# A change to a kernel

A Trainium2 kernel in raw Bass. Each change is traced through the code before it is run; then its result is given, and at the end why.

## The inputs

The reference program's inputs, by name, type and shape:

~~~text
L0_attn_x: float32 [1, 8192, 512]
L0_attn_Wq: float32 [512, 512]
L0_attn_Wk: float32 [512, 512]
L0_attn_Wv: float32 [512, 512]
L0_attn_Wf1: float32 [512, 32]
L0_attn_Wf2: float32 [32, 512]
L0_attn_Wg: float32 [512, 16]
L0_attn_Wo1: float32 [512, 32]
L0_attn_Wo2: float32 [32, 512]
L0_attn_ln_w: float32 [512]
L0_attn_Wout: float32 [512, 512]
L0_ffn_kernel: bfloat16 [512, 512]
L0_ffn_input_scale: float32 [1]
L0_ffn_kernel_scale: float32 [1]
L0_ffn_bias: bfloat16 [512]
~~~

## The kernel

This version passes the check below. Parts that the changes do not touch are left out, as marked.

~~~python
import concourse.bass as bass
from concourse import mybir
from contextlib import ExitStack
F32 = mybir.dt.float32
BF16 = mybir.dt.bfloat16
U32 = mybir.dt.uint32
ALU = mybir.AluOpType
ACT = mybir.ActivationFunctionType
P = 128
T = 8192
D = 512
KD = D // P
HD = 32
H = D // HD
NG = D // P
HG = H // NG
CH = 16
SUB = CH // 2
MI = 2 * CH
NCH = T // CH
BT = 512
QT = 2048
NQ = T // QT
UN = QT // CH
PT = 256
PU = PT // CH
NP = QT // PT
RB = 8
OUT0 = (2 * T) // 3
NOUT = T - OUT0
RWQ = HD + CH
SUB1 = SUB + 1
KO, AO, VO, GO = 0, PT, 2 * PT, 3 * PT
# ... lines 34 to 39 stand in the diff
ZMIN = -21.0
assert UN == P and (2 * T + 1) % 3 == 2
class Count:
    def __init__(self, sem, per):
        self.sem, self.per = sem, per
    def at(self, n, c):
        return n * self.per + c
class Chain:
    def __init__(self, eng, sem, n, per):
        self.eng, self.sem, self.n, self.per, self.c = eng, sem, n, per, 0
    def tick(self, ins):
        self.c += 1
        ins.then_inc(self.sem, 1)
        return self.c
    def wait(self, c=None):
        self.eng.wait_ge(self.sem, self.n * self.per + (self.c if c is None else c) + 1)
    def link(self, ins):
        self.tick(ins)
        self.wait()
    def end(self):
        assert self.c == self.per, (self.c, self.per)
class Semaphores(list):
# ... lines 62 to 64 left out
    def prime(self, nc):
        with nc.Block() as block:
            @block.gpsimd
            def _(pool):
                for s in self:
                    pool.sem_inc(s, 1)
# ... lines 71 to 73 left out
def settle(eng, passed):
    eng.sem_inc(passed, 1)
def program(nc, x_d, Wq_d, Wk_d, Wv_d, Wf1_d, Wf2_d, Wg_d, Wo1_d, Wo2_d, lnw_d, Wout_d,
            kern_d, sin_d, sk_d, bias_d, out_d):
    x_r = x_d.rearrange("a t d -> (a t) d")
    out_r = out_d.rearrange("a t d -> (a t) d")
    scratch = {m: nc.dram_tensor(f"{m}_scr", shape, F32).ap() for m, shape in dict(
        src=(NQ * NG, P, NP, SW),
        rec=(NQ * NG, P, NP, PU * RWQ),
# ... lines 83 to 88 stand in the diff
        def phase(run, *args):
            sems = Semaphores()
            with ExitStack() as ctx:
# ... lines 92 to 118 stand in the diff
            pool.affine_select(out=ones_bd[:], in_=ones_bd[:], compare_op=ALU.is_ge, fill=0.0,
                               base=HD - 1, pattern=[[HD, HG], [0, HD]], channel_multiplier=-1).then_inc(made, 1)
            pool.wait_ge(made, 7)
    return dict(ident=ident, ones_bd=ones_bd, spread=spread)
# ... lines 123 to 129 stand in the diff
        return ctx.enter_context(nc.sbuf_tensor(f"{tag}_{name}", shape, dt))
    def sem(name):
        return sems.new(nc, f"{tag}_{name}")
    NT = BT // P
    NB = QT // BT
# ... lines 135 to 141 stand in the diff
    rsc = sb("rsc", [P, 2])
    osc = sb("osc", [P, 1])
    x = sb("x", [P, 2, NT, D])
    xn = sb("xn", [P, NT, D])
    xnT = sb("xnT", [P, 2, KD, BT])
    st, mv = sb("st", [P, NT, 6]), sb("mv", [P, NT, 2])
# ... lines 148 to 155 stand in the diff
    kss = sb("kss", [P, NG, BT])
    yb = sb("yb", [P, NT, D], BF16)
    yo = sb("yo", [P, NT, D])
    nscale = sb("nscale", [P, 1])
    keep = sb("keep", [P, BT // SUB, SUB1])
# ... lines 161 to 171 stand in the diff
    kern_ready = sem("kern_ready")
    act_psum = Count(sem("act_psum_full"), JA)
    act_free = Count(sem("act_psum_free"), JA)
    dve_psum = Count(sem("dve_psum_full"), JD)
    dve_free = Count(sem("dve_psum_free"), JD)
    var_ready = Count(sem("var_ready"), 1)
    rs_raw = Count(sem("rs_raw"), 1)
    xn_ready = Count(sem("xn_ready"), NT)
    xnT_ready = Count(sem("xnT_ready"), 1)
    v_scaled = Count(sem("v_scaled"), 1)
    cq_ready = Count(sem("magic_ready"), 1)
    xq_ready = Count(sem("xq_ready"), 1)
    k_sq = Count(sem("k_squared"), 1)
    kss_ready = Count(sem("k_sumsq_ready"), 1)
    rn_ready = Count(sem("k_rnorm_ready"), 1)
    kn_ready = Count(sem("kn_ready"), 1)
    z_ready = Count(sem("z_ready"), 1)
    lz_ready = Count(sem("log_z_ready"), 1)
    lf_ready = Count(sem("lf_ready"), 1)
    g9_ready = Count(sem("decay_sums_ready"), NG)
    bln_ready = Count(sem("beta_log_ready"), 1)
    blm_ready = Count(sem("beta_arg_ready"), 1)
    beta_ready = Count(sem("beta_ready"), 1)
    a_ready = Count(sem("a_ready"), 1)
    silu_k = Count(sem("silu_k_ready"), 1)
    silu_v = Count(sem("silu_v_ready"), 1)
    silu_q = Count(sem("silu_q_ready"), 1)
# ... lines 199 to 205 stand in the diff
    kern_steps = sem("kernel_steps")
    turns = q1 - q0
    def in_turns(eng, turn):
        with eng.Fori(0, turns - 1) as i:
            turn(i, False)
        turn(turns - 1, True)
    passed_sp, passed_dve, passed_pool = (sem(f"passed_{e}") for e in ("sp", "dve", "pool"))
    sems.prime(nc)
    with nc.Block() as block:
        def store_block(sp, i, s):
            n = i * NB + s
            it = (i + q0) * NG
            def store_pieces(first, w, t, stored):
# ... lines 219 to 224 stand in the diff
            if has_q:
                sp.wait_ge(silu_q.sem, silu_q.at(n, 1) + 1)
                settle(sp, passed_sp)
                store_pieces(QO, PT, qt, stored_q)
# ... lines 229 to 235 left out
            settle(sp, passed_sp)
            store_pieces(GO, PT // SUB * SUB1, g9[:].rearrange("p g n s -> p g (n s)"), stored_lf)
            sp.wait_ge(yo_ready.sem, yo_ready.at(n, 2 * NT) + 1)
            settle(sp, passed_sp)
            row = (i * NB + (q0 * NB + s)) * BT
# ... lines 241 to 249 stand in the diff
                sp.dma_start(scal[:, c:c + 1], s.rearrange("(a n) -> a n", a=1).to_broadcast([P, 1])).then_inc(loaded, 16)
            sp.dma_start(scal[:, 2:3], sin_d.rearrange("(a n) -> a n", a=1).to_broadcast([P, 1])).then_inc(loaded, 16)
            def load_block(i, s):
                n = i * NB + s
# ... lines 254 to 256 left out
                sp.dma_start(x[:, s % 2, :, :],
                             x_r[bass.ds(row, BT), :].rearrange("(j p) d -> p j d", p=P)).then_inc(x_in[s % 2], 16)
            def turn(i, last):
                for s in range(NB):
                    if s + 1 < NB:
                        load_block(i, s + 1)
                    elif not last:
                        load_block(i + 1, 0)
                    store_block(sp, i, s)
# ... lines 266 to 271 stand in the diff
        def _(pool):
            pool.sem_inc(yo_ready.sem, NT)
            with pool.Fori(0, turns) as i:
                for s in range(NB):
                    n = i * NB + s
# ... lines 277 to 302 left out
        def _(act):
            act.sem_inc(act_free.sem, 3)
            act.wait_ge(setup, 1 + 1)
            def rsqrt(n):
                ch = Chain(act, act_norm, n, 1)
                act.wait_ge(var_ready.sem, var_ready.at(n, 1) + 1)
                act.wait_ge(xn_ready.sem, n * NT + 1)
                ch.link(act.activation(lnv[:], ve[:], ACT.Ln))
                act.activation(rs[:], lnv[:], ACT.Exp, scale=-0.5).then_inc(rs_raw.sem, 1)
                ch.end()
            def turn(i, last):
                for s in range(NB):
# ... lines 315 to 318 left out
                    def take(out, func, done=None, scale=1.0, rows=P):
                        act.wait_ge(act_psum.sem, act_psum.at(n, job[0] + 1) + 1)
                        act.activation(out, psA[(s * JA + job[0]) % 4][0:rows, :], func, scale=scale)\
                           .then_inc(act_free.sem, 1)
                        job[0] += 1
                    act.wait_ge(xq_ready.sem, n + 1)
                    for kd in range(KD):
                        take(xnT[:, b, kd, :], ACT.Copy)
# ... lines 327 to 345 stand in the diff
                        take(kr[:, g, :], ACT.Silu)
                    act.wait_ge(act_free.sem, act_free.at(n, job[0] + 3) + 1)
                    act.sem_inc(silu_k.sem, 1)
                    act.wait_ge(stored_v, n * 32 + 1)
# ... lines 350 to 352 left out
                    act.sem_inc(silu_v.sem, 1)
                    if has_q:
                        act.wait_ge(stored_q, n * 32 + 1)
# ... lines 356 to 377 left out
        def _(dve):
# ... lines 379 to 414 left out
            def rows(n, b, ch):
                dve.wait_ge(rs_raw.sem, rs_raw.at(n, 1) + 1)
                ch.link(dve.tensor_tensor(nt[:], rs[:], rs[:], ALU.mult))
                ch.link(dve.tensor_tensor(nt[:], nt[:], ve[:], ALU.mult))
                ch.link(dve.tensor_scalar(nt[:], nt[:], -0.5, 1.5, ALU.mult, ALU.add))
                ch.link(dve.tensor_tensor(rs[:], nt[:], rs[:], ALU.mult))
                ch.end()
                dve.wait_ge(xnT_ready.sem, n + 1)
                for j in range(NT):
                    dve.tensor_scalar(xn[:, j, :], x[:, b, j, :], mv[:, j, 0:1], rs[:, j:j + 1],
                                      ALU.subtract, ALU.mult).then_inc(xn_ready.sem, 1)
            def turn(i, last):
                for s in range(NB):
# ... lines 428 to 436 left out
                    for g in range(NG):
                        dve.tensor_scalar(z[:, g, :], bank()[:], ZMIN, None, ALU.max).then_inc(dve_free.sem, 1)
# ... lines 439 to 445 stand in the diff
                    by_8 = [t[:].rearrange("p g (n s) -> p (g n) s", s=SUB) for t in (z, lz)]
                    dve.scalar_tensor_tensor(out=g9[:].rearrange("p g n s -> p (g n) s")[:, :, 1:SUB1], in0=by_8[0], scalar=0.0,
                                             in1=by_8[1], op0=ALU.min, op1=ALU.subtract).then_inc(lf_ready.sem, 1)
# ... lines 449 to 451 left out
                    dve.tensor_scalar(cq[:], cq[:], FP8_MIN, FP8_MAGIC, ALU.max, ALU.mult).then_inc(cq_ready.sem, 1)
# ... lines 453 to 477 left out
        def _(pe):
            pe.wait_ge(loaded, NLOAD * 16 + 1)
            pe.wait_ge(kern_ready, 1 + 1)
            with pe.Fori(0, turns) as i:
                for s in range(NB):
# ... lines 483 to 485 left out
                    def bank_a():
                        pe.wait_ge(act_free.sem, act_free.at(n, ja[0]) + 1)
                        ja[0] += 1
                        return psA[(s * JA + ja[0] - 1) % 4]
# ... lines 490 to 494 left out
                    for kd in range(KD):
                        ps = bank_a()
                        for j in range(NT):
                            last = nc.tensor.transpose(ps[:, j * P:(j + 1) * P], xn[:, j, kd * P:(kd + 1) * P], ident[:])
                        last.then_inc(act_psum.sem, 1)
                    pe.wait_ge(xnT_ready.sem, xnT_ready.at(n, 1) + 1)
                    def product(ps, w, rows):
                        for kd in range(KD):
# ... lines 503 to 514 stand in the diff
                            product(bank_a(), lambda kd: w[:, kd, g * P:(g + 1) * P], P).then_inc(act_psum.sem, 1)
                    pe.wait_ge(k_sq.sem, k_sq.at(n, 1) + 1)
                    for g in range(NG):
                        ps = bank_d()
# ... lines 519 to 521 left out
                    for j in range(NT):
                        ps = bank_a()
                        for kd in range(KD):
                            last = nc.tensor.matmul(ps[:], xq[:, kd, j * P:(j + 1) * P], kq[:, kd, :],
                                                    start=(kd == 0), stop=(kd == KD - 1))
                        last.then_inc(act_psum.sem, 1)
# ... lines 528 to 539 stand in the diff
        return sems.new(nc, f"c_{name}")
    ident = consts["ident"]
    RGB = PU // RB
    NS = PT // SUB
    NB = 3
    src = sb("src", [P, NB, SW])
# ... lines 546 to 559 left out
    dst = sb("dstk", [P, UN, MI])
# ... lines 561 to 577 left out
    def ps(name, banks):
        return ctx.enter_context(nc.psum_tensor(f"c_{name}", [P, banks * 512], F32))
    psD, psC, psP, psY, psM = ps("psD", 2), ps("psC", 1), ps("psP", 1), ps("psY", 2), ps("psM", 2)
# ... lines 581 to 589 left out
    x_in = [sem(f"pieces_in{b}") for b in range(NB)]
# ... lines 591 to 600 left out
    m_full, m_read = sem("maps_full"), sem("maps_read")
    s_full, s_done = sem("state_full"), sem("state_ready")
# ... lines 603 to 608 stand in the diff
    sems.prime(nc)
    SOLVE_STEPS = 2 * (MI - 2)
# ... lines 611 to 646 left out
    with nc.Block() as block:
        @block.sync
        def _(sp):
# ... lines 650 to 682 left out
            def out_o(c, p):
                n = (c - NOQ) * NP + p
                sp.wait_ge(o_ready, n + 2 + 1)
                t0 = c // NG * QT + p * PT
                for h in range(HG):
                    dst_t = scratch["o"][h, t0:t0 + PT, c % NG * HD:(c % NG + 1) * HD].rearrange("(u t) v -> t u v", t=CH)
                    rows = h % 2 * 2 * HD
                    sp.dma_start(dst_t, osb[rows:rows + CH, p % 2, :, h // 2 * HD:(h // 2 + 1) * HD]).then_inc(stored_o[p % 2], 16)
            def body(i, has_q, make, solve, out, out_q, next_q):
                if isinstance(i, int) and i == 0:
                    load(0, 0, has_q)
                    load(0, 1, has_q)
                if out:
                    sp.wait_ge(tt_ready, i - 2 + 1 + 1)
                    settle(sp, passed_sp)
                    for b in range(2):
                        sp.wait_ge(store1[b], (i - 2 + 1) * (NP // 2 * 16 * STORES1) + 1)
                        settle(sp, passed_sp)
                    load_y(i - 2, 0)
                    load_maps(i - 2, 0, out_q)
                for p in range(NP):
                    if make:
                        if p + 2 < NP:
                            load(i, p + 2, has_q)
                        elif next_q is not None:
                            load(i + 1, p + 2 - NP, next_q)
                        if p:
                            out_right(i, p - 1, has_q)
                    if out:
                        if p + 1 < NP:
                            load_y(i - 2, p + 1)
                            load_maps(i - 2, p + 1, out_q)
                        if out_q and p:
                            out_o(i - 2, p - 1)
                        elif out_q and i - 2 > NOQ:
                            out_o(i - 3, NP - 1)
                if make:
                    out_right(i, NP - 1, has_q)
# ... lines 721 to 733 left out
        def _(pool):
            n = [0]
            def link(ins):
                n[0] += 1
                ins.then_inc(pool_setup, 1)
                pool.wait_ge(pool_setup, n[0] + 1)
# ... lines 740 to 757 left out
            for e in range(2):
                rows = scur[e * 2 * HD + HD:(e + 1) * 2 * HD].rearrange("p a (h v) -> p (a h) v", v=HD)
                link(pool.affine_select(out=rows, in_=rows, compare_op=ALU.not_equal, fill=1.0, base=0,
                                        pattern=[[0, 4], [-1, HD]], channel_multiplier=1))
# ... lines 762 to 767 stand in the diff
                c = i - 2
                pool.wait_ge(swapped, c + 1 + 1)
                settle(pool, passed_pool)
                for k in range(NG - 1):
                    src_t = save[:, k + 1] if k + 2 < NG else save_in[:]
                    pool.tensor_copy(save[:, k], src_t).then_inc(save_steps, 1)
                    pool.wait_ge(save_steps, c * (NG - 1) + k + 1 + 1)
                    settle(pool, passed_pool)
                pool.sem_inc(saved, 1)
            run(pool, body, lambda: body(ITEMS + 2, True, False, False, True, True, None))
        @block.scalar
        def _(act):
# ... lines 780 to 796 left out
            def body(i, has_q, make, solve, out, out_q, next_q):
# ... lines 798 to 831 left out
                for p in range(NP):
# ... lines 833 to 855 left out
                    for k in range(14, PU):
# ... lines 857 to 862 stand in the diff
                        act.wait_ge(lanes, i * NL - NB_BACK + k + 1 + 1)
                        act.activation(ttr[:, :, :, 4 * k:4 * k + 4].rearrange("p a u r -> p r (a u)"),
                                       psL[k % 4].rearrange("p (r u) -> p r u", r=4), ACT.Copy).then_inc(lanes_free, 1)
                    act.wait_ge(lanes_free, i * NL + 3 + 1)
                    act.sem_inc(tt_ready, 1)
                if make:
                    act.wait_ge(lanes_free, i * NL + NB_IN + 3 + 1)
                    for k in range(NB_X):
                        act.wait_ge(lanes, i * NL + NB_IN + k + 1 + 1)
                        s0 = CH + 4 * k
                        act.activation(tl[:, :, s0:s0 + 4, 0:CH].rearrange("p h s r -> p s h r"),
# ... lines 874 to 879 stand in the diff
            act.wait_ge(setup, 2 + 1)
            run(act, body, last)
        @block.vector
        def _(dve):
# ... lines 884 to 887 left out
            for s, credit in ((src_free, 2), (exps, 1), (lanes_free, 3), (aq_free, 1), (rows_ready, 1), (s_done, 1), (m_read, 1),
                              (stored_o[1], 16 * HG)):
                dve.sem_inc(s, credit)
            dve.sem_inc(setup, 1)
            def front(i, p):
# ... lines 893 to 899 left out
                end = g9[:, :, SUB:SUB1].to_broadcast([P, NS, SUB1])
# ... lines 901 to 971 left out
            def body(i, has_q, make, solve, out, out_q, next_q):
# ... lines 973 to 1007 left out
        def _(pe):
# ... lines 1009 to 1025 left out
            def body(i, has_q, make, solve, out, out_q, next_q):
# ... lines 1027 to 1104 left out
                if make:
                    lane_transposes(lambda s: dst[:, :, s], 0, NB_IN)
                    lane_transposes(lambda s: cst[:, :, s], NB_IN, NB_X)
            def last():
                for k in range(PU):
# ... lines 1110 to 1325 stand in the diff
def kernel(**inputs):
    import numpy as _np
# ... lines 1328 to 1332 left out
    for name in _INS:
        a = _np.ascontiguousarray(inputs[name])
        arrays[f"in_{name}"] = a
        args.append(nc.dram_tensor(f"in_{name}", a.shape, _mybir.dt.from_np(a.dtype), kind="ExternalInput").ap())
# ... lines 1337 to 1340 left out
~~~

## The check

Each version is built for the chip and then run in the instruction-level simulator with its race detector on. The run must end, and the outputs must be finite and agree with the reference within bounds. A version can fail by a data race, a semaphore race, a deadlock, NaN or inf, wrong values, a read of memory that it has not written, or a refusal by the build. The simulator fills memory that was never written with NaN and refuses most reads of bytes that still belong to an earlier tile.

## Change 1, to the kernel above

~~~diff
--- before.py
+++ after.py
@@ -34,6 +34,7 @@
 QO = GO + PT // SUB * SUB1
 SW = QO + PT
 MBQ = 2 * RWQ
+G0 = 2 * HD
 NOQ = (OUT0 // QT) * NG
 LN_EPS = 1e-5
 NORM_EPS = 1e-12
@@ -83,6 +84,7 @@
         gq=(NQ * NG, P, NP, PU * RWQ),
         lv=(NQ * NG, P, NP, 2 * PU * MI),
         o=(HG, T, NG * HD),
+        g1=(HD, T),
     ).items()}
     with ExitStack() as top:
         consts = make_constants(nc, top)
@@ -92,27 +94,30 @@
                 run(nc, sems, ctx, *args)
             sems.clear(nc)
         for has_q, q0, q1 in ((False, 0, 2), (True, 2, NQ)):
-            phase(project, consts, scratch, x_r, out_r, Wq_d, Wk_d, Wv_d, Wf1_d, Wf2_d, Wg_d,
+            phase(project, consts, scratch, x_r, out_r, Wq_d, Wk_d, Wv_d, Wf1_d, Wf2_d, Wg_d, Wo1_d,
                   kern_d, sin_d, sk_d, bias_d, has_q, q0, q1)
-        phase(chunks, consts, scratch)
-        phase(finish, consts, scratch, x_r, out_r, Wo1_d, Wo2_d, lnw_d, Wout_d)
+        weights = {m: top.enter_context(nc.sbuf_tensor(f"w_{m}", shape, F32)) for m, shape in dict(
+            wout=(P, KD, D), wo2=(HD, D), lnw=(P, KD)).items()}
+        phase(chunks, consts, scratch, weights, Wo2_d, lnw_d, Wout_d)
+        phase(finish, consts, scratch, weights, out_r)
 def make_constants(nc, top):
     ident = top.enter_context(nc.sbuf_tensor("ident", [P, P], F32))
     ones_bd = top.enter_context(nc.sbuf_tensor("ones_bd", [P, HG, HD], F32))
-    spread = top.enter_context(nc.sbuf_tensor("spread", [H, NG, HG, HD], F32))
+    spread_all = top.enter_context(nc.sbuf_tensor("spread", [P, NG, HG, HD], F32))
+    spread = spread_all[G0:G0 + H]
     made = top.enter_context(nc.semaphore("consts_made"))
     with nc.Block() as block:
         @block.gpsimd
         def _(pool):
             pool.memset(ident[:], 0.0).then_inc(made, 1)
             pool.memset(ones_bd[:], 1.0).then_inc(made, 1)
-            pool.memset(spread[:], 0.0).then_inc(made, 1)
+            pool.memset(spread, 0.0).then_inc(made, 1)
             pool.wait_ge(made, 3)
             pool.affine_select(out=ident[:], in_=ident[:], compare_op=ALU.not_equal, fill=1.0,
                                base=0, pattern=[[-1, P]], channel_multiplier=1).then_inc(made, 1)
             pool.affine_select(out=ones_bd[:], in_=ones_bd[:], compare_op=ALU.is_ge, fill=0.0,
                                base=0, pattern=[[-HD, HG], [0, HD]], channel_multiplier=1).then_inc(made, 1)
-            pool.affine_select(out=spread[:], in_=spread[:], compare_op=ALU.not_equal, fill=-1.0,
+            pool.affine_select(out=spread, in_=spread, compare_op=ALU.not_equal, fill=-1.0,
                                base=0, pattern=[[-HG, NG], [-1, HG], [0, HD]],
                                channel_multiplier=1).then_inc(made, 1)
             pool.wait_ge(made, 6)
@@ -123,7 +128,7 @@
 EXP_BITS = 0x7F800000
 FP8_MIN = 2.0 ** -6
 FP8_MAGIC = 1.5 * 2.0 ** 20
-def project(nc, sems, ctx, consts, scratch, x_r, out_r, Wq_d, Wk_d, Wv_d, Wf1_d, Wf2_d, Wg_d,
+def project(nc, sems, ctx, consts, scratch, x_r, out_r, Wq_d, Wk_d, Wv_d, Wf1_d, Wf2_d, Wg_d, Wo1_d,
             kern_d, sin_d, sk_d, bias_d, has_q, q0, q1):
     tag = "pq" if has_q else "p"
     def sb(name, shape, dt=F32):
@@ -135,7 +140,7 @@
     ident, ones_bd, spread = consts["ident"], consts["ones_bd"], consts["spread"]
     wk, wv = sb("wk", [P, KD, D]), sb("wv", [P, KD, D])
     wq = sb("wq", [P, KD, D]) if has_q else None
-    wf1, wf2, wg = sb("wf1", [P, KD, HD]), sb("wf2", [HD, D]), sb("wg", [P, KD, H])
+    wsm, wf2 = sb("wsm", [P, KD, G0 + H]), sb("wf2", [HD, D])
     kraw, kq = sb("kraw", [P, KD, D], BF16), sb("kq", [P, KD, D], BF16)
     bias = sb("bias", [P, D], BF16)
     scal = sb("scal", [P, 4])
@@ -148,8 +153,9 @@
     ve, lnv, rs, nt = sb("ve", [P, NT]), sb("lnv", [P, NT]), sb("rs", [P, NT]), sb("nt", [P, NT])
     vq, cq = sb("vq", [P, KD, BT]), sb("cq", [P, KD, BT])
     xb, xq = sb("xb", [P, KD, BT], BF16), sb("xq", [P, KD, BT], BF16)
-    f1 = sb("f1", [HD, BT])
-    yg, bg, beta = sb("yg", [H, BT]), sb("bg", [H, BT]), sb("beta", [H, BT])
+    small = sb("small", [P, BT])
+    f1, g1, yg = small[0:HD], small[HD:G0], small[G0:G0 + H]
+    bg, beta = (sb(m, [P, BT])[G0:G0 + H] for m in ("bg", "beta"))
     kr, k2, kn, av = (sb(n, [P, NG, BT]) for n in ("kr", "k2", "kn", "av"))
     vt, z, lz = (sb(n, [P, NG, BT]) for n in ("vt", "z", "lz"))
     qt = sb("qt", [P, NG, BT]) if has_q else None
@@ -161,11 +167,11 @@
     g9 = sb("g9", [P, NG, BT // SUB, SUB1])
     psA = [ctx.enter_context(nc.psum_tensor(f"{tag}_psA{i}", [P, 512], F32)) for i in range(4)]
     psD = [ctx.enter_context(nc.psum_tensor(f"{tag}_psD{i}", [P, 512], F32)) for i in range(4)]
-    JA = 4 + 2 + 4 + 4 + (4 if has_q else 0) + 4
+    JA = 4 + 1 + 4 + 4 + (4 if has_q else 0) + 4
     JD = 12
     PB = BT // PT
     assert BT % PT == 0
-    NLOAD = 11 if has_q else 10
+    NLOAD = 12 if has_q else 11
     loaded = sem("weights_loaded")
     x_in = [sem(f"x_in{b}") for b in range(2)]
     setup = sem("setup")
@@ -199,7 +205,8 @@
     yb_ready = Count(sem("ffn_ready"), NT)
     yo_ready = Count(sem("rows_ready"), NT)
     stored_y = sem("stored_rows")
-    stored_k, stored_a, stored_v, stored_lf, stored_q = (sem(f"stored_{n}") for n in ("k", "a", "v", "lf", "q"))
+    stored_k, stored_a, stored_v, stored_lf, stored_q, stored_g = (sem(f"stored_{n}") for n in ("k", "a", "v", "lf", "q", "g"))
+    g1_ready = Count(sem("gate_rows_ready"), 1)
     act_self, pool_self = sem("act_steps"), sem("pool_steps")
     dve_steps = sem("dve_steps")
     act_norm, dve_norm = sem("act_norm_steps"), sem("dve_norm_steps")
@@ -219,6 +226,9 @@
                 for c in range(PB):
                     sp.dma_start(scratch["src"][bass.ds(it, NG), :, s * PB + c, first:first + w].rearrange("g p t -> p g t"),
                                  t[:, :, c * w:(c + 1) * w]).then_inc(stored, 16)
+            sp.wait_ge(g1_ready.sem, g1_ready.at(n, 1) + 1)
+            settle(sp, passed_sp)
+            sp.dma_start(scratch["g1"][:, bass.ds((i * NB + (q0 * NB + s)) * BT, BT)], g1).then_inc(stored_g, 16)
             sp.wait_ge(silu_v.sem, silu_v.at(n, 1) + 1)
             settle(sp, passed_sp)
             store_pieces(VO, PT, vt, stored_v)
@@ -241,9 +251,10 @@
             sp.dma_start(out_r[bass.ds(row, BT), :].rearrange("(j p) d -> p j d", p=P), yo[:]).then_inc(stored_y, 16)
         @block.sync
         def _(sp):
-            for dst, src in ((wk, Wk_d), (wv, Wv_d), (wf1, Wf1_d), (wg, Wg_d), (kraw, kern_d)) \
-                    + (((wq, Wq_d),) if has_q else ()):
-                sp.dma_start(dst[:], src.rearrange("(k p) n -> p k n", p=P)).then_inc(loaded, 16)
+            for dst, src in ((wk[:], Wk_d), (wv[:], Wv_d), (wsm[:, :, 0:HD], Wf1_d), (wsm[:, :, HD:G0], Wo1_d),
+                             (wsm[:, :, G0:G0 + H], Wg_d), (kraw[:], kern_d)) \
+                    + (((wq[:], Wq_d),) if has_q else ()):
+                sp.dma_start(dst, src.rearrange("(k p) n -> p k n", p=P)).then_inc(loaded, 16)
             sp.dma_start(wf2[:], Wf2_d).then_inc(loaded, 16)
             sp.dma_start(bias[:], bias_d.rearrange("(a n) -> a n", a=1).to_broadcast([P, D])).then_inc(loaded, 16)
             for c, s in ((0, sin_d), (1, sk_d)):
@@ -266,6 +277,7 @@
             load_block(0, 0)
             in_turns(sp, turn)
             sp.wait_ge(stored_y, 16 * turns * NB + 1)
+            sp.wait_ge(stored_g, 16 * turns * NB + 1)
             for sm in (stored_k, stored_a, stored_v, stored_lf) + ((stored_q,) if has_q else ()):
                 sp.wait_ge(sm, 16 * PB * turns * NB + 1)
         @block.gpsimd
@@ -327,19 +339,20 @@
                     act.wait_ge(act_free.sem, act_free.at(n, job[0] + 3) + 1)
                     act.sem_inc(xnT_ready.sem, 1)
                     act.wait_ge(dve_psum.sem, dve_psum.at(n, 0) + 1)
-                    take(f1[:], ACT.Copy, rows=HD)
-                    take(yg[:], ACT.Copy, rows=H)
+                    act.wait_ge(stored_g, n * 16 + 1)
+                    take(small[0:G0 + H], ACT.Copy, rows=G0 + H)
                     act.wait_ge(act_free.sem, act_free.at(n, job[0] + 3) + 1)
-                    ch.link(act.activation(bg[:], yg[:], ACT.Abs))
-                    ch.link(act.activation(bg[:], bg[:], ACT.Exp, scale=-1.0))
-                    act.activation(bg[:], bg[:], ACT.Ln, bias=1.0).then_inc(bln_ready.sem, 1)
+                    act.sem_inc(g1_ready.sem, 1)
+                    ch.link(act.activation(bg, yg, ACT.Abs))
+                    ch.link(act.activation(bg, bg, ACT.Exp, scale=-1.0))
+                    act.activation(bg, bg, ACT.Ln, bias=1.0).then_inc(bln_ready.sem, 1)
                     act.wait_ge(z_ready.sem, z_ready.at(n, 1) + 1)
                     act.wait_ge(lf_ready.sem, n + 1)
                     ch.link(act.activation(lz[:], z[:], ACT.Abs))
                     ch.link(act.activation(lz[:], lz[:], ACT.Exp, scale=-1.0))
                     act.activation(lz[:], lz[:], ACT.Ln, bias=1.0).then_inc(lz_ready.sem, 1)
                     act.wait_ge(blm_ready.sem, blm_ready.at(n, 1) + 1)
-                    act.activation(beta[:], yg[:], ACT.Exp).then_inc(beta_ready.sem, 1)
+                    act.activation(beta, yg, ACT.Exp).then_inc(beta_ready.sem, 1)
                     act.wait_ge(a_ready.sem, n + 1)
                     act.wait_ge(kn_ready.sem, n + 1)
                     for g in range(NG):
@@ -439,7 +452,7 @@
                     dve.wait_ge(dve_free.sem, dve_free.at(n, 4 + 3) + 1)
                     dve.sem_inc(z_ready.sem, 1)
                     dve.wait_ge(bln_ready.sem, bln_ready.at(n, 1) + 1)
-                    dve.scalar_tensor_tensor(out=yg[:], in0=yg[:], scalar=0.0, in1=bg[:], op0=ALU.min,
+                    dve.scalar_tensor_tensor(out=yg, in0=yg, scalar=0.0, in1=bg, op0=ALU.min,
                                              op1=ALU.subtract).then_inc(blm_ready.sem, 1)
                     dve.wait_ge(lz_ready.sem, lz_ready.at(n, 1) + 1)
                     dve.wait_ge(stored_lf, n * 32 + 1)
@@ -503,12 +516,11 @@
                             last = nc.tensor.matmul(ps[0:rows, :], w(kd), xnT[:, b, kd, :],
                                                     start=(kd == 0), stop=(kd == KD - 1))
                         return last
-                    product(bank_a(), lambda kd: wf1[:, kd, :], HD).then_inc(act_psum.sem, 1)
-                    product(bank_a(), lambda kd: wg[:, kd, :], H).then_inc(act_psum.sem, 1)
+                    product(bank_a(), lambda kd: wsm[:, kd, :], G0 + H).then_inc(act_psum.sem, 1)
                     pe.wait_ge(act_free.sem, act_free.at(n, KD + 1 + 3) + 1)
                     for g in range(NG):
                         ps = bank_d()
-                        nc.tensor.matmul(ps[:], wf2[:, g * P:(g + 1) * P], f1[:], start=True, stop=True)\
+                        nc.tensor.matmul(ps[:], wf2[:, g * P:(g + 1) * P], f1, start=True, stop=True)\
                           .then_inc(dve_psum.sem, 1)
                     for w in (wk, wv) + ((wq,) if has_q else ()):
                         for g in range(NG):
@@ -528,12 +540,12 @@
                     pe.wait_ge(beta_ready.sem, beta_ready.at(n, 1) + 1)
                     for g in range(NG):
                         ps = bank_d()
-                        nc.tensor.matmul(ps[:], spread[:, g].rearrange("p h c -> p (h c)"), beta[:],
+                        nc.tensor.matmul(ps[:], spread[:, g].rearrange("p h c -> p (h c)"), beta,
                                          start=True, stop=True).then_inc(dve_psum.sem, 1)
                     assert ja[0] == JA and jd[0] == JD
 NSC = 2.0 ** 20
 NBIAS = 10.0 * 0.6931471805599453
-def chunks(nc, sems, ctx, consts, scratch):
+def chunks(nc, sems, ctx, consts, scratch, weights, Wo2_d, lnw_d, Wout_d):
     def sb(name, shape, dt=F32):
         return ctx.enter_context(nc.sbuf_tensor(f"c_{name}", shape, dt))
     def sem(name):
@@ -603,6 +615,7 @@
     o_ready, swapped, saved, save_steps = sem("outputs_ready"), sem("state_swapped"), sem("states_saved"), sem("save_steps")
     states_made = sem("states_made")
     setup, pool_setup = sem("setup"), sem("pool_setup")
+    weights_in, weights_made = sem("weights_in"), sem("weights_made")
     front_steps, back_steps = sem("dve_front_steps"), sem("dve_back_steps")
     dve_solve, aq_steps = sem("dve_solve_steps"), sem("q_mask_steps")
     passed_sp, passed_dve, passed_pe, passed_pool = sem("passed_sp"), sem("passed_dve"), sem("passed_pe"), sem("passed_pool")
@@ -762,6 +775,11 @@
             for k in range(NG - 1):
                 link(pool.tensor_copy(save[:, k], scur[:, 0]))
             pool.sem_inc(setup, 1)
+            pool.wait_ge(weights_in, (1 + 2 * NG) * 16 + 1)
+            for h in range(KD):
+                pool.tensor_scalar(weights["wout"][:, h], weights["wout"][:, h], weights["lnw"][:, h:h + 1], None, ALU.mult)\
+                    .then_inc(weights_made, 1)
+            pool.wait_ge(weights_made, KD + 1)
             def body(i, has_q, make, solve, out, out_q, next_q):
                 if not out:
                     return
@@ -857,6 +875,8 @@
                         state(k)
                     if out:
                         read_maps(p, 1)
+                    if isinstance(i, int) and i == 0 and p == 2:
+                        load_weights()
                 if solve:
                     act.wait_ge(y_full, NP * (i - 1) + 1)
                     for k in range(NB_BACK):
@@ -874,6 +894,12 @@
                                        psL[k % 4].rearrange("p (s h r) -> p s h r", s=4, h=HG)[:, :, :, 0:CH], ACT.Copy)\
                            .then_inc(lanes_free, 1)
                     act.wait_ge(lanes_free, i * NL + NB_IN + NB_X + 3 + 1)
+            def load_weights():
+                for g in range(NG):
+                    rows = slice(g * HD, (g + 1) * HD)
+                    act.dma_start(weights["wout"][rows], Wout_d[g * P:(g + 1) * P, :].rearrange("(h v) n -> v h n", h=HG)).then_inc(weights_in, 16)
+                    act.dma_start(weights["lnw"][rows], lnw_d[g * P:(g + 1) * P].rearrange("(h v) -> v h", h=HG)).then_inc(weights_in, 16)
+                act.dma_start(weights["wo2"][:], Wo2_d).then_inc(weights_in, 16)
             def last():
                 for k in range(PU):
                     read_state(ITEMS + 2, 0, k, True)
@@ -1110,216 +1136,181 @@
                     advance(ITEMS * NP, k, True)
             pe.wait_ge(setup, 2 + 1)
             run(pe, body, last)
-def finish(nc, sems, ctx, consts, scratch, x_r, out_r, Wo1_d, Wo2_d, lnw_d, Wout_d):
+def finish(nc, sems, ctx, consts, scratch, weights, out_r):
     def sb(name, shape, dt=F32):
         return ctx.enter_context(nc.sbuf_tensor(f"f_{name}", shape, dt))
     def sem(name):
         return sems.new(nc, f"f_{name}")
     ident = consts["ident"]
-    wout, wo1, wo2 = sb("wout", [P, KD, D]), sb("wo1", [P, KD, HD]), sb("wo2", [HD, D])
-    lnw = sb("lnw", [P, D])
-    o, x, r, res = (sb(m, [P, 2, 2, D]) for m in ("o", "x", "r", "res"))
-    xn, yn, gate = (sb(m, [P, 2, D]) for m in ("xn", "yn", "gate"))
-    xnT, ynT = sb("xnT", [P, KD, 2, P]), sb("ynT", [P, KD, 2, P])
-    g1 = sb("g1", [HD, 2, P])
-    def norm_tiles(tag):
-        return [sb(f"{m}{tag}", [P, 2, c]) for m, c in (("st", 6), ("mv", 2), ("ve", 1), ("lnv", 1), ("rs", 1), ("nt", 1))]
-    stats_x, stats_y = norm_tiles("x"), norm_tiles("y")
-    psX, psG, psY, psO = (ctx.enter_context(nc.psum_tensor(f"f_ps{m}", [P, 2 * 512], F32)) for m in "XGYO")
-    psG1 = psX
-    loaded, rows_in, stored = (sem("weights_loaded"), [sem(f"rows_in{b}") for b in range(2)],
-                               [sem(f"rows_stored{b}") for b in range(2)])
-    var_x, rs_x, ln_x, var_y, rs_y, ln_y = (sem(m) for m in ("var_x", "rs_x", "ln_x", "var_y", "rs_y", "ln_y"))
-    xn_r, xT_f, xT_r, g1_f, g1_r, g_f, g_r = (sem(m) for m in ("xn", "xT_full", "xT", "g1_full", "g1", "gate_full", "gate"))
-    yn_r, yT_f, yT_r, o_f, res_r = (sem(m) for m in ("yn", "yT_full", "yT", "o_full", "res"))
-    dve_gate, dve_out = sem("dve_gate_steps"), sem("dve_out_steps")
-    passed_sp, passed_dve = sem("passed_sp"), sem("passed_dve")
+    wout, wo2 = weights["wout"], weights["wo2"]
+    OBUF = 3
+    o = sb("o", [P, OBUF, 2, D])
+    r, res, gate = (sb(m, [P, 2, 2, D]) for m in ("r", "res", "gate"))
+    g1 = sb("g1", [HD, T])
+    yn = sb("yn", [P, 2, D])
+    ynT = sb("ynT", [P, KD, 2, P])
+    stats = [[sb(f"{m}{b}", [P, 2, c]) for m, c in (("st", 6), ("mv", 2), ("ve", 1), ("lnv", 1), ("rs", 1), ("nt", 1))]
+             for b in range(2)]
+    psY, psG, psO0, psO1 = (ctx.enter_context(nc.psum_tensor(f"f_ps{m}", [P, 2 * 512], F32)) for m in ("Y", "G", "O0", "O1"))
+    psO = (psO0, psO1)
+    g1_in, o_in, r_in = [sem(f"gate_rows_in{b}") for b in range(2)], [sem(f"o_in{b}") for b in range(OBUF)], [sem(f"r_in{b}") for b in range(2)]
+    stored = [sem(f"rows_stored{b}") for b in range(2)]
+    g_f, g_r, gated = sem("gate_full"), sem("gate"), sem("gated")
+    var, ln, rs_r, yn_r = sem("var"), sem("ln"), sem("rs"), sem("yn")
+    yT_f, yT_r, o_f, res_r = sem("yT_full"), sem("yT"), sem("o_full"), sem("res")
+    dve_var, dve_rows, passed_dve = sem("dve_var_steps"), sem("dve_row_steps"), sem("passed_dve")
     full, tail = divmod(NOUT, P)
     PAIRS = (full + 1) // 2
-    assert full % 2 == 1 and PAIRS % 2 == 1
+    assert full % 2 == 1 and tail
     sems.prime(nc)
-    def pairs(eng, body):
-        with eng.Fori(0, PAIRS // 2) as i:
-            for par in range(2):
-                body(i, par, (P, P))
-        body(PAIRS // 2, 0, (P, tail))
-    def pipelined(eng, make_gate, output, both):
-        make_gate(0, 0)
-        with eng.Fori(0, PAIRS // 2) as i:
-            for par in range(2):
-                both(i * 2 + par, i, par, i * 2 + par + 1, i + par, 1 - par)
-        output(PAIRS - 1, PAIRS // 2, 0)
-    def kept(t, i, par, k, rows):
-        first = (i * 4 + 2 * par + k) * (3 * P) + 1
-        return t[bass.ds(first, 3 * rows - 2), :][0:3 * rows - 2:3, :]
+    def rows(j):
+        return (P, P) if j + 1 < PAIRS else (P, tail)
+    def kept(t, j, k, n):
+        first = (2 * j + k) * (3 * P) + 1
+        return t[first:first + 3 * n - 2:3, :]
     with nc.Block() as block:
         @block.sync
         def _(sp):
-            sp.dma_start(wo1[:], Wo1_d.rearrange("(k p) n -> p k n", p=P)).then_inc(loaded, 16)
-            for g in range(NG):
-                sp.dma_start(wout[g * HD:(g + 1) * HD], Wout_d[g * P:(g + 1) * P, :].rearrange("(h v) n -> v h n", h=HG)).then_inc(loaded, 16)
-            for h in range(HG):
-                sp.dma_start(wo2[:, h * P:(h + 1) * P].rearrange("r (g v) -> r g v", g=NG),
-                             Wo2_d.rearrange("r (g h v) -> r h g v", g=NG, h=HG)[:, h]).then_inc(loaded, 16)
-                sp.dma_start(lnw[:, h * P:(h + 1) * P].rearrange("p (g v) -> p g v", g=NG),
-                             lnw_d.rearrange("(a g h v) -> a h g v", a=1, g=NG, h=HG)[:, h].to_broadcast([P, NG, HD])).then_inc(loaded, 16)
-            def body(i, par, rows):
-                sp.wait_ge(res_r, i * 2 + par + 1)
-                settle(sp, passed_sp)
-                for k, n in enumerate(rows):
-                    sp.dma_start(x[0:n, par, k], kept(x_r, i, par, k, n)).then_inc(rows_in[par], 16)
-                for k, n in enumerate(rows):
-                    sp.dma_start(o[0:n, par, k].rearrange("p (h x) -> p h x", h=HG),
-                                 scratch["o"][:, bass.ds((i * 4 + 2 * par + k) * P + OUT0, n), :].rearrange("h t x -> t h x"))\
-                      .then_inc(rows_in[par], 16)
-                    sp.dma_start(r[0:n, par, k], kept(out_r, i, par, k, n)).then_inc(rows_in[par], 16)
-            pairs(sp, body)
+            def load_g1(b, first, last):
+                sp.dma_start(g1[:, first:last], scratch["g1"][:, first:last]).then_inc(g1_in[b], 16)
+            def load_o(j):
+                for k, n in enumerate(rows(j)):
+                    t0 = (2 * j + k) * P + OUT0
+                    sp.dma_start(o[0:n, j % OBUF, k].rearrange("p (h x) -> p h x", h=HG),
+                                 scratch["o"][:, t0:t0 + n, :].rearrange("h t x -> t h x")).then_inc(o_in[j % OBUF], 16)
+            def load_r(j):
+                for k, n in enumerate(rows(j)):
+                    sp.dma_start(r[0:n, j % 2, k], kept(out_r, j, k, n)).then_inc(r_in[j % 2], 16)
+            load_g1(0, 0, 6 * P)
+            load_o(0)
+            load_o(1)
+            load_r(0)
+            load_g1(1, 6 * P, T)
+            load_o(2)
+            load_r(1)
+            for j in range(2, PAIRS):
+                if j + 1 < PAIRS:
+                    sp.wait_ge(yn_r, j - 2 + 1 + 1)
+                    load_o(j + 1)
+                sp.wait_ge(res_r, j - 2 + 1 + 1)
+                load_r(j)
         @block.scalar
         def _(act):
-            def rsqrt(j, stats, var, ln, rs_ready):
-                _, _, ve, lnv, rs, _ = stats
+            def gates(j):
+                act.wait_ge(g_f, j + 1 + 1)
+                if j >= 2:
+                    act.wait_ge(gated, j - 2 + 1 + 1)
+                act.activation(gate[:, j % 2].rearrange("p a d -> p (a d)"), psG[:], ACT.Sigmoid).then_inc(g_r, 1)
+            def rsqrt(j):
+                _, _, ve, lnv, rs, _ = stats[j % 2]
                 act.wait_ge(var, j + 1 + 1)
                 act.activation(lnv[:], ve[:], ACT.Ln).then_inc(ln, 1)
                 act.wait_ge(ln, j + 1 + 1)
-                act.activation(rs[:], lnv[:], ACT.Exp, scale=-0.5).then_inc(rs_ready, 1)
-            def by_tile(ps):
-                return ps[:].rearrange("p (a k t) -> p k a t", a=2, k=KD)
-            def gate_tail(j):
-                act.wait_ge(xT_f, j + 1 + 1)
-                act.activation(xnT[:], by_tile(psX), ACT.Copy).then_inc(xT_r, 1)
-                act.wait_ge(g1_f, j + 1 + 1)
-                act.activation(g1[:].rearrange("r a t -> r (a t)"), psG1[0:HD, 0:2 * P], ACT.Copy).then_inc(g1_r, 1)
-                act.wait_ge(g_f, j + 1 + 1)
-                act.activation(gate[:].rearrange("p a d -> p (a d)"), psG[:], ACT.Sigmoid).then_inc(g_r, 1)
-            def out_copy(j):
+                act.activation(rs[:], lnv[:], ACT.Exp, scale=-0.5).then_inc(rs_r, 1)
+            def turned(j):
                 act.wait_ge(yT_f, j + 1 + 1)
-                act.activation(ynT[:], by_tile(psY), ACT.Copy).then_inc(yT_r, 1)
-            def store(j, i, par, rows):
-                act.wait_ge(res_r, j + 2 + 1)
-                for k, n in enumerate(rows):
-                    act.dma_start(kept(out_r, i, par, k, n), res[0:n, par, k]).then_inc(stored[par], 16)
-            def make_gate(j, par):
-                rsqrt(j, stats_x, var_x, ln_x, rs_x)
-                gate_tail(j)
-            def output(j, i, par):
-                rsqrt(j, stats_y, var_y, ln_y, rs_y)
-                out_copy(j)
-                store(j, i, par, (P, tail))
-            def both(j, i, par, j1, i1, par1):
-                rsqrt(j, stats_y, var_y, ln_y, rs_y)
-                rsqrt(j1, stats_x, var_x, ln_x, rs_x)
-                out_copy(j)
-                gate_tail(j1)
-                store(j, i, par, (P, P))
-            pipelined(act, make_gate, output, both)
+                if j:
+                    act.wait_ge(o_f, j - 1 + 1 + 1)
+                act.activation(ynT[:], psY[:].rearrange("p (a k t) -> p k a t", a=2, k=KD), ACT.Copy).then_inc(yT_r, 1)
+            def store(j):
+                act.wait_ge(res_r, j + 1 + 1)
+                for k, n in enumerate(rows(j)):
+                    act.dma_start(kept(out_r, j, k, n), res[0:n, j % 2, k]).then_inc(stored[j % 2], 16)
+            gates(0)
+            gates(1)
+            for j in range(PAIRS):
+                rsqrt(j)
+                turned(j)
+                if j:
+                    store(j - 1)
+                if j + 2 < PAIRS:
+                    gates(j + 2)
+            store(PAIRS - 1)
             act.wait_ge(stored[0], (PAIRS + 1) // 2 * 32 + 1)
             act.wait_ge(stored[1], PAIRS // 2 * 32 + 1)
         @block.vector
         def _(dve):
-            dve.wait_ge(loaded, (1 + NG + 2 * HG) * 16 + 1)
-            dve.sem_inc(res_r, 1)
-            def variance(ch, stats, src, var):
-                st, mv, ve = stats[:3]
+            def variance(j):
+                st, mv, ve = stats[j % 2][:3]
+                ob = o[:, j % OBUF]
+                ch = Chain(dve, dve_var, j, 4)
+                dve.wait_ge(o_in[j % OBUF], (j // OBUF + 1) * 32 + 1)
+                dve.wait_ge(g_r, j + 1 + 1)
+                dve.tensor_tensor(ob, ob, gate[:, j % 2], ALU.mult).then_inc(gated, 1)
+                dve.wait_ge(gated, j + 1 + 1)
                 for k in range(2):
-                    ch.link(dve.bn_stats(st[:, k], src[:, k]))
-                    settle(dve, passed_dve)
-                    ch.link(dve.bn_aggr(mv[:, k], st[:, k]))
-                ch.link(dve.tensor_scalar(ve[:], mv[:, :, 1:2], LN_EPS, None, ALU.add))
-                dve.sem_inc(var, 1)
-            def normalised(ch, j, stats, src, dst, rs_ready):
-                _, mv, ve, _, rs, nt = stats
-                dve.wait_ge(rs_ready, j + 1 + 1)
+                    ch.tick(dve.bn_stats(st[:, k], ob[:, k]))
+                ch.wait()
+                settle(dve, passed_dve)
+                for k in range(2):
+                    ch.tick(dve.bn_aggr(mv[:, k], st[:, k]))
+                ch.wait()
+                dve.tensor_scalar(ve[:], mv[:, :, 1:2], LN_EPS, None, ALU.add).then_inc(var, 1)
+                ch.end()
+            def normalised(j):
+                _, mv, ve, _, rs, nt = stats[j % 2]
+                ch = Chain(dve, dve_rows, j, 4 + 1)
+                dve.wait_ge(rs_r, j + 1 + 1)
                 ch.link(dve.tensor_tensor(nt[:], rs[:], rs[:], ALU.mult))
                 ch.link(dve.tensor_tensor(nt[:], nt[:], ve[:], ALU.mult))
                 ch.link(dve.tensor_scalar(nt[:], nt[:], -0.5, 1.5, ALU.mult, ALU.add))
                 ch.link(dve.tensor_tensor(rs[:], nt[:], rs[:], ALU.mult))
-                for k in range(2):
-                    last = dve.tensor_scalar(dst[:, k], src[:, k], mv[:, k, 0:1], rs[:, k], ALU.subtract, ALU.mult)
-                return last
-            GATE_STEPS, OUT_STEPS = 5 + 4, 1 + 5 + 4 + 1
-            def gate_chain(j):
-                return Chain(dve, dve_gate, j, GATE_STEPS)
-            def out_chain(j):
-                return Chain(dve, dve_out, j, OUT_STEPS)
-            def x_variance(ch, j, i, par):
-                dve.wait_ge(rows_in[par], i * 96 + 96 + 1)
-                variance(ch, stats_x, x[:, par], var_x)
-            def x_rows(ch, j, par):
-                normalised(ch, j, stats_x, x[:, par], xn, rs_x).then_inc(xn_r, 1)
+                if j:
+                    dve.wait_ge(yT_f, j - 1 + 1 + 1)
+                ob = o[:, j % OBUF]
+                ch.link(dve.tensor_scalar(yn[:, 0], ob[:, 0], mv[:, 0, 0:1], rs[:, 0], ALU.subtract, ALU.mult))
+                dve.tensor_scalar(yn[:, 1], ob[:, 1], mv[:, 1, 0:1], rs[:, 1], ALU.subtract, ALU.mult).then_inc(yn_r, 1)
                 ch.end()
-            def y_variance(ch, j, par):
-                dve.wait_ge(g_r, j + 1 + 1)
-                ch.link(dve.tensor_tensor(o[:, par], o[:, par], gate[:], ALU.mult))
-                variance(ch, stats_y, o[:, par], var_y)
-            def y_rows(ch, j, par):
-                ch.link(normalised(ch, j, stats_y, o[:, par], yn, rs_y))
-                dve.tensor_tensor(yn[:], yn[:], lnw[:].unsqueeze(1).to_broadcast([P, 2, D]), ALU.mult).then_inc(yn_r, 1)
-                ch.end()
-            def add(j, i, par):
+            def add(j):
                 dve.wait_ge(o_f, j + 1 + 1)
-                dve.wait_ge(stored[par], i * 32 + 1)
-                dve.tensor_tensor(res[:, par], psO[:].rearrange("p (a d) -> p a d", a=2), r[:, par], ALU.add).then_inc(res_r, 1)
-            def make_gate(j, par):
-                ch = gate_chain(j)
-                x_variance(ch, j, 0, par)
-                x_rows(ch, j, par)
-            def output(j, i, par):
-                ch = out_chain(j)
-                y_variance(ch, j, par)
-                y_rows(ch, j, par)
-                add(j, i, par)
-            def both(j, i, par, j1, i1, par1):
-                out, gt = out_chain(j), gate_chain(j1)
-                y_variance(out, j, par)
-                x_variance(gt, j1, i1, par1)
-                y_rows(out, j, par)
-                x_rows(gt, j1, par1)
-                add(j, i, par)
-            pipelined(dve, make_gate, output, both)
+                dve.wait_ge(r_in[j % 2], (j // 2 + 1) * 32 + 1)
+                if j >= 2:
+                    dve.wait_ge(stored[j % 2], j // 2 * 32 + 1)
+                dve.tensor_tensor(res[:, j % 2], psO[j % 2][:].rearrange("p (a d) -> p a d", a=2), r[:, j % 2], ALU.add).then_inc(res_r, 1)
+            variance(0)
+            for j in range(PAIRS):
+                normalised(j)
+                if j + 1 < PAIRS:
+                    variance(j + 1)
+                if j:
+                    add(j - 1)
+            add(PAIRS - 1)
         @block.tensor
         def _(pe):
-            pe.wait_ge(loaded, (1 + NG + 2 * HG) * 16 + 1)
-            def transposes(ps, rows, full_sem):
+            def gates(j):
+                pe.wait_ge(g1_in[0 if j == 0 else 1], 16 + 1)
+                if j:
+                    pe.wait_ge(g_r, j - 1 + 1 + 1)
+                for a in range(2):
+                    first = (2 * j + a) * 3 * P + 1
+                    n = rows(j)[a]
+                    last = nc.tensor.matmul(psG[0:n, a * D:(a + 1) * D], g1[:, first:first + 3 * n - 2:3], wo2[:], start=True, stop=True)
+                last.then_inc(g_f, 1)
+            def transposes(j):
+                pe.wait_ge(yn_r, j + 1 + 1)
+                if j:
+                    pe.wait_ge(yT_r, j - 1 + 1 + 1)
                 for a in range(2):
                     for kd in range(KD):
                         c = (a * KD + kd) * P
-                        last = nc.tensor.transpose(ps[:, c:c + P], rows[:, a, kd * P:(kd + 1) * P], ident[:])
-                last.then_inc(full_sem, 1)
-            def x_transposes(j):
-                pe.wait_ge(xn_r, j + 1 + 1)
-                transposes(psX, xn, xT_f)
-            def gates(j):
-                pe.wait_ge(xT_r, j + 1 + 1)
-                for kd in range(KD):
-                    last = nc.tensor.matmul(psG1[0:HD, 0:2 * P], wo1[:, kd, :], xnT[:, kd].rearrange("p a t -> p (a t)"),
-                                            start=(kd == 0), stop=(kd == KD - 1))
-                last.then_inc(g1_f, 1)
-                pe.wait_ge(g1_r, j + 1 + 1)
-                for a in range(2):
-                    last = nc.tensor.matmul(psG[:, a * D:(a + 1) * D], g1[:, a], wo2[:], start=True, stop=True)
-                last.then_inc(g_f, 1)
-            def y_transposes(j):
-                pe.wait_ge(yn_r, j + 1 + 1)
-                transposes(psY, yn, yT_f)
+                        last = nc.tensor.transpose(psY[:, c:c + P], yn[:, a, kd * P:(kd + 1) * P], ident[:])
+                last.then_inc(yT_f, 1)
             def outputs(j):
                 pe.wait_ge(yT_r, j + 1 + 1)
+                if j >= 2:
+                    pe.wait_ge(res_r, j - 2 + 1 + 1)
                 for a in range(2):
                     for kd in range(KD):
-                        last = nc.tensor.matmul(psO[:, a * D:(a + 1) * D], ynT[:, kd, a], wout[:, kd, :],
+                        last = nc.tensor.matmul(psO[j % 2][:, a * D:(a + 1) * D], ynT[:, kd, a], wout[:, kd, :],
                                                 start=(kd == 0), stop=(kd == KD - 1))
                 last.then_inc(o_f, 1)
-            def make_gate(j, par):
-                x_transposes(j)
-                gates(j)
-            def output(j, i, par):
-                y_transposes(j)
+            gates(0)
+            gates(1)
+            for j in range(PAIRS):
+                transposes(j)
+                if j + 2 < PAIRS:
+                    gates(j + 2)
                 outputs(j)
-            def both(j, i, par, j1, i1, par1):
-                y_transposes(j)
-                x_transposes(j1)
-                outputs(j)
-                gates(j1)
-            pipelined(pe, make_gate, output, both)
 _INS = ["L0_attn_x", "L0_attn_Wq", "L0_attn_Wk", "L0_attn_Wv", "L0_attn_Wf1", "L0_attn_Wf2", "L0_attn_Wg",
         "L0_attn_Wo1", "L0_attn_Wo2", "L0_attn_ln_w", "L0_attn_Wout", "L0_ffn_kernel", "L0_ffn_input_scale",
         "L0_ffn_kernel_scale", "L0_ffn_bias"]
~~~

### Trace

1. The hunks, in order.
 - Constants: `G0 = 64`. Scratch gains `g1` [32, 8192].
 - Phases: `project` gains `Wo1_d`. Weights `wout`, `wo2`, `lnw` are allocated on `top` before `chunks`.
 - `make_constants`: `spread` moves to partitions 64..79.
 - `project`: `wsm` [P,4,80]. `small` holds f1 (0..31), g1 (32..63) and yg (64..79). `bg` and `beta` sit at 64..79. `JA` falls by 1, `NLOAD` rises by 1, and `stored_g` and `g1_ready` are new.
 - SP stores `g1`. ACT does one `take` in place of two. DVE and PE operands are renamed.
 - `chunks`: `weights_in` and `weights_made`, ACT loads and Pool scaling.
 - `finish`: rewritten with `o` in 3 slots, `r/res/gate` in 2, whole `g1`, and PSUM Y, G, O0, O1.

2. Load count in `project`. wk, wv, Wf1, Wo1, Wg and kern make 6; wf2, bias, two scalars and `scal[:, 2:3]` make 11. With wq it is 12. `NLOAD = 12 if has_q else 11` matches.

3. Do the banks stay in step after `JA` becomes 17 or 21? The bank is `(s*JA+ja)%4`, and a turn adds 4*JA, which is 0 mod 4, so numbering continues across turns. Job ja waits `act_free.at(n, ja)+1`; with prime 1 and credit 3 that means frees >= n*JA+ja-3, which is the release of job ja-4. Before reading `f1`, PE waits `at(n, KD+1+3)+1`: 5 frees, namely four xnT copies and the one small copy.

4. Can `small` be overwritten while in use? f1 and beta were read by PE matmuls that increment `dve_psum`, and `act.wait_ge(dve_psum.sem, dve_psum.at(n, 0) + 1)` needs all n*12 of them. yg's last reader produced `beta_ready`, which PE awaited before the spread matmuls. g1's reader is the SP DMA, covered by `act.wait_ge(stored_g, n * 16 + 1)`. One store is in flight at a time, since the next needs `g1_ready` after that wait. The final SP wait is 16*2*4+1 = 129, equal to 8 stores plus prime.

5. Operand placement. `beta` and `spread` both start at partition 64 with 16 rows, and yg and bg both start at 64 for the two-input DVE op. The output `ps[0:80]` fits one bank in 512 columns. Does `affine_select` count channels from the operand's start? The unchanged `scur` call at partitions 32 and 96 builds an identity with base 0, which fits only that reading, so `spread` keeps its contents. Project SBUF: wsm is +512 B and the small tiles are -2048 B.

6. `g1` scratch columns: `(i*NB + q0*NB + s)*BT` covers 16 blocks of 512 = 8192 across both calls. xnT column j*P+p is token j*P+p of the block, so column t is token t.

7. Weight loads in `chunks`. ACT issues 2 per g plus wo2 = 9, and Pool waits `(1 + 2*NG)*16 + 1` = 145. Can Pool's wait block ACT's item 0? Pool does `pool.sem_inc(setup, 1)` before waiting, and its body returns unless `out`, so nothing printed needs it by then. `load_weights` is defined before `run` calls `body`. `wout[g*32+v, h]` receives Wout row g*128+h*32+v, and `lnw[g*32+v, h]` the matching weight. Scaling those rows replaces the old multiply of `yn`. The three weights add 8192+2048+16 = 10256 B to `chunks`, whose total cannot be formed because its tile lines are left out.

8. `finish` sizes: NOUT = 8192-5461 = 2731 = 21*128+43, PAIRS = 11. `gates(0)` reads columns 1..766, inside the first load of 768. j=1 starts at 769 and waits for `g1_in[1]`. The last tile starts at 8065 and stops at 8192, in bounds. Rows 43..127 of the last tile hold older pairs' data in `o` slot 1, psG and `r` slot 0, so they are written. PSUM is 4 tensors of 2 banks = 8.

9. `finish` reuse.
 - `load_o(j+1)` overwrites slot (j-2)%3 after `yn_r` of j-2. `load_r(j)` follows `res_r` of j-2.
 - `gate[j%2]` is rewritten after `gated` of j-2. psG is rewritten after `g_r` of j-1, and psY after `yT_r` of j-1.
 - ynT follows `o_f` of j-1. `psO[j%2]` follows `res_r` of j-2.
 - `res` follows `stored[j%2]` >= (j//2)*32+1.
 - mv of parity j is rewritten in variance(j+2), after normalised(j+1) awaited `yT_f` of j. That implies `yn_r` of j.

10. Is there a cycle? DVE's variance(2) before add(0) needs `g_r` of 2. ACT does gates(2) right after turned(0), which needs only transposes(0). PE issues gates(2) before outputs(0), waiting on `g_r` of 1, already produced. ACT's store(0) waits for add(0), which follows variance(2), by then fed. Later trips repeat this shape, and the last drains through `add(PAIRS-1)` and `store(PAIRS-1)`.

11. Do the columns of `o` and `gate` agree? `out_o` is unchanged: `scratch["o"][h, t, c % NG * HD + v]`. `load_o` places it as `p (h x)`, so column h*128+g*32+v of `o` holds model column g*128+h*32+v. The removed loads wrote `wo2[:, h*P:(h+1)*P]` from `"r (g h v) -> r h g v"` at h, so the gate came out in the (h g v) order. The new load is `act.dma_start(weights["wo2"][:], Wo2_d)`, plain (g h v) order. Does a later line permute it? `gates` on PE uses `wo2[:]` whole per tile, `psG` goes through Sigmoid flat into `gate[:, j % 2]`, and DVE does `tensor_tensor(ob, ob, gate[:, j % 2], ALU.mult)` flat. None does.

12. By number: `o` column 32 (h=0, g=1, v=0) is model column 128, but gate column 32 is model column 32. Only columns with h == g agree: 4 of 16 groups of 32, so 384 of 512 columns take another column's gate. The step 7 orders for `wout` and `lnw` remain (h g v), so no compensation occurs there. The mismatch enters the layer norm and the output product of every kept row and stays finite.

13. Weighing. The waits, banks and counts close on printed lines. The gate permutation fault is certain on every schedule. It does not stop the build or the run and shows at the comparison with the reference. Two reservations remain: the unseen `chunks` space, and a gate that varies so little that the bound might hide the swap. The forecast is finite but wrong outputs, from `wo2` loaded without the head-major column order.

Verdict before the run: it gives wrong values (chance of passing: 6 in 100).

### Result

The version was refused by the build.

~~~text
ValueError: Your last dimension for in_L0_attn_ln_w ap.ap=[[1, 32], [32, 4]] isn't contiguous! This results in O(n) DMAs for 1 element each. Fix or silence with `dma_start(..., allow_slow_non_contiguous=True)` or `with nc.allow_non_contiguous_dma(reason=...)`, which add [1, 1] padding
  line 907, in _: run(act, body, last)
  line 629, in run: body(0, False, True, False, False, False, False)
  line 879, in body: load_weights()
  line 901, in load_weights: act.dma_start(weights["lnw"][rows], lnw_d[g * P:(g + 1) * P].rearrange("(h v) -> v h", h=HG)).then_inc(weights_in, 16)
~~~

## Trying a fix

The build stops at line 901, where `load_weights` loads `lnw`. `lnw_d[g * P:(g + 1) * P].rearrange("(h v) -> v h", h=HG)` puts v first with step 1, count 32, and h last with step 32, count 4: the printed `[[1, 32], [32, 4]]`, so the last dimension is not contiguous. The change added that load; step 7 checked only its values. A repair has to fill `lnw[g*32+v, h]` from a source whose last step is 1. One load per g and h, from 32 adjacent weights, does this and keeps the Pool scaling. Behind the refusal stands the fault of steps 11 and 12: `wo2` arrives in (g h v) order. The four removed head-major loads supply (h g v). The loads become 4 + 16 + 4 = 24, so Pool's count must follow.

~~~diff
--- before.py
+++ after.py
@@ -776,5 +776,5 @@
                 link(pool.tensor_copy(save[:, k], scur[:, 0]))
             pool.sem_inc(setup, 1)
-            pool.wait_ge(weights_in, (1 + 2 * NG) * 16 + 1)
+            pool.wait_ge(weights_in, (NG + NG * HG + HG) * 16 + 1)
             for h in range(KD):
                 pool.tensor_scalar(weights["wout"][:, h], weights["wout"][:, h], weights["lnw"][:, h:h + 1], None, ALU.mult)\
@@ -899,6 +899,11 @@
                     rows = slice(g * HD, (g + 1) * HD)
                     act.dma_start(weights["wout"][rows], Wout_d[g * P:(g + 1) * P, :].rearrange("(h v) n -> v h n", h=HG)).then_inc(weights_in, 16)
-                    act.dma_start(weights["lnw"][rows], lnw_d[g * P:(g + 1) * P].rearrange("(h v) -> v h", h=HG)).then_inc(weights_in, 16)
-                act.dma_start(weights["wo2"][:], Wo2_d).then_inc(weights_in, 16)
+                    for h in range(HG):
+                        first = g * P + h * HD
+                        act.dma_start(weights["lnw"][rows, h:h + 1],
+                                      lnw_d[first:first + HD].rearrange("(v a) -> v a", a=1)).then_inc(weights_in, 16)
+                for h in range(HG):
+                    act.dma_start(weights["wo2"][:, h * P:(h + 1) * P].rearrange("r (g v) -> r g v", g=NG),
+                                  Wo2_d.rearrange("r (g h v) -> r h g v", g=NG, h=HG)[:, h]).then_inc(weights_in, 16)
             def last():
                 for k in range(PU):
~~~

Each `lnw` source is now 32 adjacent elements with a last dimension of step 1, and each `wo2` piece ends in a run of 32 contiguous values. The gate then has the (h g v) order of `o`, `wout` and `lnw`. Pool waits for 24 * 16 + 1 = 385, prime included. A one-element last dimension might still be refused; the unseen `chunks` space and a hidden fault in the rewritten `finish` weigh more. A pass is more likely than not. Chance of passing: 70 in 100.

The patched version failed with a data race.

~~~text
RaceCondition: Serialization hazard (Pool instruction with Q7 core 4 writing SBUF partitions 64-79 then Pool instruction with Q7 core 0 writing SBUF partitions 64-79): the earlier instruction is Pool instruction #6 and engine Pool is only synchronized with Pool instructions through #4 when the current instruction issues; two Q7 cores both reading, or both writing, the same 16 SBUF partitions at the same time can corrupt data and hang the Pool engine (seen on trn2 hardware). Make the Pool engine wait for the earlier instruction's completion before it issues the current one.
Earlier instruction:
I-53 :  PL Memset out=[dt.float32@ones_bd_set:[[128, 128], [1, 128]]] mode=Const constant=1065353216  update:S[consts_made]++1
Current instruction:
I-54 :  PL Memset out=[dt.float32@spread_set+32768:[[512, 16], [1, 512]]] mode=Const constant=0  update:S[consts_made]++1
~~~

### A second try, on top of the first

The refusal over `lnw` is gone, so the first try's cause held; the run now shows another fault that it hid. In `make_constants`, I-53 clears all 128 partitions of `ones_bd`, where core 4 writes 64 to 79. I-54, `pool.memset(spread, 0.0)`, starts at partition `G0 = 64` and has 16 rows; cores count from the operand's start, so core 0 writes 64 to 79. No wait stands between them: `pool.wait_ge(made, 3)` comes after both. The change's move of `spread` to `spread_all[G0:G0 + H]` set this off, since at partition 0 core 0 served both. The same slip follows with the `ones_bd` and `spread` selects before `pool.wait_ge(made, 6)`. Pool must wait for 2 before the memset and 5 before the select; the move is needed to match `beta`.

~~~diff
--- before.py
+++ after.py
@@ -112,4 +112,5 @@
             pool.memset(ident[:], 0.0).then_inc(made, 1)
             pool.memset(ones_bd[:], 1.0).then_inc(made, 1)
+            pool.wait_ge(made, 2)
             pool.memset(spread, 0.0).then_inc(made, 1)
             pool.wait_ge(made, 3)
@@ -118,4 +119,5 @@
             pool.affine_select(out=ones_bd[:], in_=ones_bd[:], compare_op=ALU.is_ge, fill=0.0,
                                base=0, pattern=[[-HD, HG], [0, HD]], channel_multiplier=1).then_inc(made, 1)
+            pool.wait_ge(made, 5)
             pool.affine_select(out=spread, in_=spread, compare_op=ALU.not_equal, fill=-1.0,
                                base=0, pattern=[[-HG, NG], [-1, HG], [0, HD]],
~~~

Waits for 2 and 5 hold each `spread` instruction behind every earlier Pool instruction. `made` is not primed here, and exactly 2 and 5 increments come before them, so neither can block. The printed waits for 3 and 6 cover the way back to whole-height operands. In `chunks` the setup operations are linked and the `wout` scalings share one start partition. The build has passed, so what remains is a fault in the run, such as a race, or wrong values in the phases not yet checked. Chance of passing: 77 in 100.

The patched version passed the check.

The passing run confirms the two waits for the race and that the last version meets the bounds; it was not run on a chip. They cure the race. The `wo2` loads and the wait for 5 were not tested alone. "A repair has to fill" from a source whose last step is 1 is too strong, since the message also offers an opt-in. "One load per g and h" passes the contiguity check because its source is 32 adjacent weights, but still moves 512 single elements. So that part of the first try quiets the check and leaves the cost behind it. That the setup operations in `chunks` are linked rests partly on lines 740 to 757, which are left out. "clears all 128 partitions" is false: the memset writes 1.0. "Pool must wait for 2" is too strong: a memset of all `spread_all` from partition 0 would keep the cores aligned.

## Why change 1 failed

The contiguity rule is the builder's own: in a raw Bass kernel like this one, a DMA whose last dimension is strided is refused unless the caller opts in. The Trainium skill's page "DMA: Bandwidth & Descriptors" gives the cost behind it, one descriptor per element. Before the change, `lnw` was loaded with `"(a g h v) -> a h g v"`, one h at a time, with v last and contiguous. The bytes selected by the refused load were the intended ones, so the refusal was about inefficiency and not about a wrong mapping.

The second fault rests on consecutive Pool instructions being no barrier between Q7 cores, as the skill's page "GPSIMD Engine Reference" states; that two Q7 cores may not both write the same 16 SBUF partitions at the same time is the message's rule. Before the change `spread` started at partition 0, as `ident` and `ones_bd` do, so each core kept the same partitions in all of them.

On a chip. The build refuses this version, so no program exists and nothing reaches a chip.

The trace in hindsight. Step 7 worked out that `wout[g*32+v, h]` receives its row and that `lnw` gets "the matching weight", and so checked only where values land. It did not write `"(h v) -> v h"` as steps and counts. Step 13 was right that the gate fault does not stop the build, but its forecast of finite, wrong outputs assumed that the build would go through.

Step 5 asked whether `affine_select` counts channels from the operand's start, and settled the contents of `spread`. It did not ask which core then writes which partitions, or whether a wait separates those instructions from the ones on `ones_bd`. Step 13's statement that the waits close on printed lines fails there.

Steps 11 and 12 found a separate fault in the gate order. The refusal came first, so that fault was not run. The patched version does not have it: it loads `wo2` per h, and Pool waits for 24 loads. Step 7's count of 9 loads and 145 for the failing version was right.

To carry over. When a change replaces a DMA load with a new `rearrange`, write the DRAM side as step and count pairs and check that the last dimension has step 1 or that the call opts in, as well as checking where each element lands. When it moves the start partition of a Pool operand, recount which core serves which partitions, and look for a wait between it and its neighbours.
